# A change to a kernel

A Trainium2 kernel in raw Bass. Each change is traced through the code before it is run; then its result is given, and at the end why.

## The inputs

From the reference program:

~~~python
kernel_name = 'mk_xattn_ffn_d1_seqx_r4_f2c84f'
~~~

The reference program's inputs, by name, type and shape:

~~~text
x: float32 [1, 2048, 256]
ctx_768: float32 [1, 1601, 192]
L0_xattn_Wq: float32 [256, 1024]
L0_xattn_Wk: float32 [192, 1024]
L0_xattn_Wv: float32 [192, 1024]
L0_xattn_Wo: float32 [1024, 256]
L0_xattn_bo: float32 [256]
L0_ffn_router_w: float32 [8, 256]
L0_ffn_w1: float32 [8, 256, 1024]
L0_ffn_b1: float32 [8, 1024]
L0_ffn_w2: float32 [8, 1024, 256]
L0_ffn_b2: float32 [8, 256]
~~~

## The kernel

This version passes the check below. Parts that the changes do not touch are left out, as marked.

~~~python
from contextlib import ExitStack
import concourse.bass as bass
from concourse import mybir
ALU = mybir.AluOpType
ACT = mybir.ActivationFunctionType
AX = mybir.AxisListType
F32 = mybir.dt.float32
F32R = mybir.dt.float32r
BF16 = mybir.dt.bfloat16
I32 = mybir.dt.int32
U32 = mybir.dt.uint32
P = 128
# ... lines 13 to 282 left out
                act.activation(std[:], mv[:, :, 1], ACT.Sqrt, bias=eps[:, 0:1]).then_inc(s_std, 1)
                for j in range(len(ct), NTJ):
                    for n in proj_before(j):
                        proj_hi(n)
                    hi(j)
                for n in range(NPJ, 2 * NPJ):
                    proj_hi(n)
                for kt in range(KT):
                    if kt == 2:
                        act.wait_ge(s_diff, 1)
                        act.activation(G.d_hi[0][:, 0:S.DIFF], kf[:, 0:S.DIFF], ACT.Copy).then_inc(s_diff_hi, 1)
                    act.wait_ge(s_v, 2 * kt + 1)
                    if kt >= VS:
                        act.wait_ge(s_vst[kt % VS], 16 * (kt // VS))
                    act.activation(v_slot[kt % VS][:, 0:512], ps[4 + (2 * kt) % 4][:], ACT.Copy).then_inc(s_vev[0], 1)
            @block.tensor
            def _(pe):
                def product(bank, terms):
                    for i, (a, b) in enumerate(terms):
                        last = pe.matmul(bank, a, b, start=(i == 0), stop=(i == len(terms) - 1))
                    return last
                def proj(n):
                    if n >= NPJ:
                        pe.wait_ge(s_stlo, n - NPJ + 1)
                    if n < NPJ:
                        hi, lo, cols = w_hi[0], w_lo[0], slice(n * S.KC, (n + 1) * S.KC)
                        terms = [(hi[:, 0, 0:P], G.c1_hi[:, cols]), (hi[:, 0, 0:P], G.c1_lo[:, cols]), (lo[:, 0, 0:P], G.c1_hi[:, cols]),
                                 (hi[:, 1, 0:P], G.c2[:, cols]), (lo[:, 1, 0:P], G.c2[:, cols])]
                    else:
                        hi, lo, cols = w_hi[1], w_lo[1], slice((n - NPJ) * S.QC, (n - NPJ + 1) * S.QC)
                        terms = [(w[:, k, 0:P], xt[:, k, cols]) for w, xt in ((hi, G.xt_hi), (hi, G.xt_lo), (lo, G.xt_hi))
                                 for k in range(KD)]
                    product(ps[4 + n % 4][:, 0:width(n)], terms).then_inc(s_proj, 1)
                pe.wait_ge(s_id, 2)
                pe.wait_ge(s_c, 64)
                for j, (src, tiles, k) in enumerate(tjobs):
                    if j == len(ct):
                        pe.wait_ge(s_lo, len(ct))
                        pe.wait_ge(s_whi, 1)
                        pe.wait_ge(s_wlo, 1)
                        for n in range(NPJ):
                            proj(n)
                    if j >= 4:
                        pe.wait_ge(s_lo, j - 3)
                    if src == "x":
                        pe.wait_ge(s_xn, tiles[-1] + 1)
                    buf = x_in if src == "x" else c_in
                    for i, t in enumerate(tiles):
                        last = pe.transpose(ps[j % 4][:, i * P:(i + 1) * P], buf[:, t, k * P:(k + 1) * P], ident[:])
                    last.then_inc(s_ps, 1)
                pe.wait_ge(s_lo, NTJ)
                pe.wait_ge(s_whi, 2)
                pe.wait_ge(s_wlo, 2)
                for n in range(NPJ, 2 * NPJ):
                    proj(n)
                pe.wait_ge(s_whi, 3)
                pe.wait_ge(s_wlo, 3)
                for j, (kt, half) in enumerate(vjobs):
                    if j < 4:
                        pe.wait_ge(s_stlo, NPJ + j + 1)
                    else:
                        pe.wait_ge(s_vev[half], kt - 1)
                    keys = slice(kt * P, (kt + 1) * P)
                    cols = slice(half * 512, half * 512 + 512)
                    product(ps[4 + j % 4][:], [(c[:, keys], w[:, k, cols]) for c, w, k in (
                        (G.c1_hi, w_hi[2], 0), (G.c1_lo, w_hi[2], 0), (G.c1_hi, w_lo[2], 0), (G.c2, w_hi[2], 1),
                        (G.c2, w_lo[2], 1))]).then_inc(s_v, 1)
                    for r in rough_after(j):
                        for hd in range(2):
                            if r == 0:
                                pe.wait_ge(s_stlo, 2 * NPJ)
                            else:
                                pe.wait_ge(G.rough_used[hd], r)
                            rough_scores(S, G, pe, ps[hd], 0, hd, 0, r)
UNITS = 4
LAG = 2
RING = 4
DVE_TILES = (2, 3, 7, 11, 12)
POOL_TILES = (0, 1, 4, 5, 6, 8, 9, 10)
GROUPS = ((0,), (1, 2), (3, 4), (5, 6), (7, 8), (9, 10), (11, 12))
# ... lines 363 to 370 stand in the diff
MAHEAD = 4
PROJ_JOBS = len(PROJ_PLACES)
def wait_for(eng, s, count):
    if not (isinstance(count, int) and count <= 0):
        eng.wait_ge(s, count)
def tile_summed(t):
    tiles = DVE_TILES if t in DVE_TILES else POOL_TILES
    return t in DVE_TILES, max(tiles.index(t), 1)
def rough_job(u, s, last):
    ahead = 1 if s < MJOBS - MAHEAD else 2
    if last and u + ahead >= UNITS:
        return None
    return (s + MAHEAD) % MJOBS, ahead
def phase_attention(nc, S, A, G, sem):
    KT, DH, NP, UQ, QC, KC = S.KT, S.DH, S.NP, S.UQ, S.QC, S.KC
    HP = P // 2
    SLOTS = UNITS * KT
    SCALE = float(DH) ** -0.5
    NMU = 2 * S.QT
    ND, NPL = len(DVE_TILES) - 1, len(POOL_TILES) - 1
    assert SLOTS % RING == 0 and KT == MJOBS == GROUPS[-1][-1] + 1 and UNITS == S.QB
    with ExitStack() as ctx:
        def sb(name, shape, dt=F32):
            return ctx.enter_context(nc.sbuf_tensor(name, shape, dt))
        wq_s = sb("wq_s", [P, 4, P], F32R)
        wk_s = sb("wk_s", [P, 4, P], F32R)
        probs = G.x_in[:].rearrange("p t d -> p (t d)").rearrange("p (r q) -> p r q", r=RING)
        acc_d = sb("acc_d", [P, UQ])
        acc_p = sb("acc_p", [P, 2, UQ])
        den_sb = G.den_sb
        den_c, rec_c = G.den_c, G.rec_c
        mx = sb("mx", [P, NMU])
        m_row = sb("m_row", [NMU, P], F32R)
        o_n = G.v_st[:, 0, :].rearrange("p (a q) -> p a q", a=2)
        o_sb, rec = G.v_st[:, 1, 0:QC], G.v_st[:, 1, QC:2 * QC]
        v0 = sb("v0", [P, NP * S.D])
        v = [v0[:, 0:KT * P].rearrange("p (t d) -> p t d", d=P), sb("v1", [P, KT, P])[:]]
        wo_in = v0[:].rearrange("p (h d) -> p h d", d=S.D)
        k1 = sb("k1", [P, 3, S.NKP], F32R)
        kw = sb("kw", [P, 2 * P + KC])
        kept = sb("kept", [P, 2, S.MC])
        for n, x in enumerate((G.k_hi, G.d_hi, G.d_lo)):
            x.append(k1[:, n, :])
        k_hi, d_hi, d_lo, q_hi, q_lo = G.k_hi, G.d_hi, G.d_lo, G.q_hi, G.q_lo
        ps_s = ctx.enter_context(nc.psum_tensor("ps_s", [P, 2, 2 * QC], F32))
        ps_m = ctx.enter_context(nc.psum_tensor("ps_m", [P, 2, QC], F32))
        ps_o = ctx.enter_context(nc.psum_tensor("ps_o", [P, QC], F32))
        ps_x = ctx.enter_context(nc.psum_tensor("ps_x", [P, QC], F32))
        w_loaded, v_loaded = sem("w_loaded"), [sem(f"v_loaded{b}") for b in range(2)]
        mrow_placed = sem("mrow_placed")
        o_stored = [sem(f"o_stored{b}") for b in range(2)]
        den_moved, rec_stored, rec_placed = sem("den_moved"), sem("rec_stored"), sem("rec_placed")
        scores_ready, exp_done, pv_done = sem("scores_ready"), sem("exp_done"), sem("pv_done")
        rough_ready, rough_used = G.rough_ready, G.rough_used
        max_ready, maxt_ready, mrow_ready = (sem(n) for n in ("max_ready", "maxt_ready", "mrow_ready"))
        proj_ready, stage_hi, stage_lo = sem("proj_ready"), sem("stage_hi"), sem("stage_lo")
        first_lo, diff_done, diff_hi_done, diff_lo_done = (sem(n) for n in ("first_lo", "diff_done", "diff_hi_done", "diff_lo_done"))
        tail_kept = sem("tail_kept")
        kept_made, kept_read = sem("kept_made"), sem("kept_read")
        summed_dve, summed_pool = sem("summed_dve"), sem("summed_pool")
        joined = sem("joined")
        wo_loaded, wo_hi_done, wo_split = sem("wo_loaded"), sem("wo_hi_done"), sem("wo_split")
        den_ready, den_copied, rec_ready, o_copied, o_ready = sem("den_ready"), sem("den_copied"), sem("rec_ready"), sem("o_copied"), sem("o_ready")
        def x_wait(pe, p, u, s, last):
            first = isinstance(p, int) and p == 0
            users = [((a, DEN_SLOT), den_copied, UNITS * p + a) for a in range(1 if first else 0, UNITS)]
            users += [((a, MROW_SLOT), mrow_ready, UNITS * p + a + 2) for a in range(UNITS)]
            users += [(at, stage_lo, proj_count(p, n) + 1) for n, at in enumerate(PROJ_PLACES) if proj_here(n, first, last)]
            users = [((-1, MROW_SLOT), mrow_ready, UNITS * p + 1)] + [x for x in users if x[0] < (u, s)]
            at, copied, count = max(users, key=lambda x: x[0])
            pe.wait_ge(copied, count)
        def used_count(unit, j, hd):
            if hd == 0:
                return unit * MJOBS + j
            read = j - sum(k < j for k in KEPT)
            return MJOBS + (MJOBS - len(KEPT)) * (unit - 1) + read if not (isinstance(unit, int) and unit == 0) else j
        def pe_rough(pe, b, c, j, unit, heads=(0, 1)):
            for hd in heads:
                if hd and (j - 1) % MJOBS in KEPT:
                    pe.wait_ge(kept_made, kept_count((j - 1) % MJOBS, unit if j else unit - 1) + 1)
# ... lines 451 to 695 left out
        def act_pair(act, p, b, first=False, last=False):
# ... lines 697 to 710 left out
            def copies(u, s):
# ... lines 712 to 721 left out
                if (u, s) in DIFF_HI and not last:
                    act_diff(act, DIFF_HI.index((u, s)), 1 - b, p)
# ... lines 724 to 763 left out
        def pool_pair(pool, p, b, first=False, last=False):
            for u in range(UNITS):
# ... lines 766 to 768 left out
                for k in range(NPL):
# ... lines 770 to 774 left out
                    if (u, k) in DIFF_LO and not last:
                        pool_diff_lo(pool, DIFF_LO.index((u, k)), 1 - b, p)
# ... lines 777 to 1090 left out
        before = sb("before", [P, P], BF16)
# ... lines 1092 to 1597 left out
~~~

## The check

Each version is built for the chip and then run in the instruction-level simulator with its race detector on. The run must end, and the outputs must be finite and agree with the reference within bounds. A version can fail by a data race, a semaphore race, a deadlock, NaN or inf, wrong values, a read of memory that it has not written, or a refusal by the build. The simulator fills memory that was never written with NaN and refuses most reads of bytes that still belong to an earlier tile. The race detector takes semaphore waits and drains, with what follows from them, as order. Queue order serves between TensorE's matmuls and transposes, except in the row-tile case below; on another engine it does not order a compute instruction's write after an earlier compute instruction's read, whatever the distance. It also counts as data races, when nothing orders them, two engines on one PSUM bank and 32-partition quadrant, reads included; two matmuls from different row tiles of one tiling mode into one bank and quadrant; and two Pool instructions in which different Q7 cores both read or both write the same 16 partitions, the cores being counted from each operand's start partition. A wait on an engine's compute instruction covers its earlier compute instructions. Most reads of SBUF or PSUM bytes last written under another tensor's name are refused, padding included.

## Change 1, to the kernel above

~~~diff
--- before.py
+++ after.py
@@ -363,8 +363,8 @@
 PROJ_PLACES = tuple((u, s) for u in range(UNITS) for s in (2, 8))
 PROJ_BLOCKS = (("q", 3), ("k", 0), ("q", 0), ("k", 1), ("k", 2), ("k", 3), ("q", 1), ("q", 2))
 DIFF_POOL = ((1, 0), (1, 5), (2, 0), (2, 5))
-DIFF_HI = ((1, 4), (1, 10), (2, 4), (2, 12))
-DIFF_LO = ((1, 2), (1, 6), (2, 2), (3, 0))
+DIFF_HI = ((1, 4), (1, 12), (2, 4), (2, 12))
+DIFF_LO = ((1, 2), (1, 7), (2, 2), (2, 7))
 DIFF_KEEP = ((1, 8), (2, 0), (2, 8))
 DEN_SLOT, MROW_SLOT = 4, 10
 MAX_SLOT, REC_SLOT, NORM_ADD = 9, 7, 6
~~~

### Trace

1. The diff has one hunk with two changed constants.
- `DIFF_HI`: entry 1 goes from (1, 10) to (1, 12). It places the ScalarE call `act_diff(act, 1, 1 - b, p)` in unit 1. By the phase A analogue it rounds a difference chunk into `d_hi`, and it touches `diff_hi_done`, `diff_done` and the `d_hi` buffer.
- `DIFF_LO`: entry 1 goes from (1, 6) to (1, 7), and entry 3 from (3, 0) to (2, 7). It places the Pool call `pool_diff_lo(pool, i, 1 - b, p)`, which touches `d_lo`, `diff_lo_done` and a wait on ScalarE's result.
- No shape, bank, name or semaphore is added.

2. Are the new places reached at all? The Pool loop is `for k in range(NPL)` with `NPL = len(POOL_TILES) - 1`. `POOL_TILES = (0, 1, 4, 5, 6, 8, 9, 10)` has 8 entries, so NPL = 7 and k runs 0..6. The test is `if (u, k) in DIFF_LO and not last:`. Old pairs (1, 2), (1, 6), (2, 2), (3, 0) all have k ≤ 6. New pairs (1, 7) and (2, 7) have k = 7, outside the range.

3. Is there some second path that handles k = 7? The lines 766 to 768 and 770 to 774 left out stand before the test; 777 onward is left out too, so a trailing test for `k == NPL` could stand there. The printed test sits inside the k loop, and before the change no entry had k = 7, so a special tail call keyed on (u, 7) would have had no use in the passing version. From the printed loop, u = 1 emits index 0 only (k = 2) and u = 2 emits index 2 only (k = 2). Indices 1 and 3 are never emitted.

4. What depends on them? Phase A gives the pattern: `act.activation(G.d_hi[0]...).then_inc(s_diff_hi, 1)`. In the pair loop `diff_lo_done` is the counter for the four low parts of the next pair. With four calls per pair, a consumer for pair p+1 waits for a count proportional to 4. With two calls, the semaphore reaches only half. The waiting lines, in 451 to 695 or 1092 on, are left out, so the exact count is not visible; `assert`s printed do not cover `DIFF_LO`.

5. Trace of the first trips on Pool, unit 1: k = 0, 1 sums; k = 2 emits `pool_diff_lo(..., 0, ...)`; k = 3..6 emits no low part; the unit ends. Unit 2: k = 2 emits index 2. Unit 3: k = 0 formerly index 3, now nothing. So `diff_lo_done` gains 2 rather than 4 per pair, provided the helper increments once per call, as its name and the per-index call suggest. If index 2 waits for ScalarE by a static count (index-based), it still completes.

6. If the wait were counted some other way, two of the four chunks of `d_lo` for the next pair would go unwritten: that would read `k1[:, 2, :]` unwritten, or stale data from an earlier pair. The `G.d_lo` list has two buffers, of which `k1` is never filled by phase A in the printed lines. So the alternative to a deadlock is a read of never-written bytes or wrong values. A waiting TensorE that counts four increments is the likelier form, as a cross-engine semaphore wait is what orders Pool's write before the matmul read; the Trainium skill's hang page names an unsatisfiable set of semaphore waits as a usual cause of a kernel-level hang.

7. `DIFF_HI` (1, 12): is slot 12 reached? `KT == MJOBS == GROUPS[-1][-1] + 1` gives KT = 13, slots 0..12, and (2, 12) was already used in the passing code. The test `if (u, s) in DIFF_HI and not last` sits in `copies(u, s)`, whose callers are left out. Since (2, 12) works through the same function and `DIFF_HI.index` gives 1, the call is reached if `copies` is called uniformly over units, which the left-out lines must decide. It follows `DIFF_POOL` (1, 5) and precedes (2, 4), so index order is kept: 4, 12 of unit 1, then 4, 12 of unit 2.

8. Would the delayed high part alone cause a cycle? The old low index 1 was at (1, 6), paired with high at (1, 10); moving the high part to slot 12 explains the intended shift of the low part to a later tile, but k = 7 is one past the last loop trip. The high move itself adds lateness, not a loss.

9. Weighing. The certain fact is that low parts 1 and 3 are never issued, on every schedule. The first consequence is that a wait for the full `diff_lo_done` count in the next pair is never met, so TensorE stops and the others pile up behind it. Less likely is a read of unwritten `d_lo` bytes, or wrong values, if the wait does not count all four. The forecast is a hang.

Verdict before the run: it deadlocks (chance of passing: 4 in 100).

### Result

The version deadlocked.

~~~text
DeadlockException: Deadlock detected!
simulate(): machine quiescent with 13 timeline(s) still parked — deadlock:
  Core 0: ACT waits for PL, PL waits for ACT.
  The program has branches, so an instruction said to be still to come may never run.
  Core 0: ACT is stuck at I-5477 (Activation, kernel.py:548): diff_lo_done (Sem164) is 1 and must be >= 2. PL I-9648 (TensorTensor, kernel.py:545) would add 1, but comes 7 instructions after I-9637, where PL is stuck; 4 more instructions would add to it.
  Core 0: PL is stuck at I-9637 (EventSemaphore, just before kernel.py:637): exp_done (Sem153) is 27 and must be >= 28. ACT I-5484 (Activation, kernel.py:709) would add 1, but comes 4 instructions after I-5477, where ACT is stuc
~~~

## Trying a fix

Steps 2 and 3 found it: `DIFF_LO` entries (1, 7) and (2, 7) are unreachable. ACT, likely at `DIFF_KEEP` (2, 0), needs `diff_lo_done` 2 and sees 1; Pool, at `exp_done` 27, needs 28 from ACT's later exp. Both parts need reachable trips: k = 6.

~~~diff
--- before.py
+++ after.py
@@ -365,5 +365,5 @@
 DIFF_POOL = ((1, 0), (1, 5), (2, 0), (2, 5))
 DIFF_HI = ((1, 4), (1, 12), (2, 4), (2, 12))
-DIFF_LO = ((1, 2), (1, 7), (2, 2), (2, 7))
+DIFF_LO = ((1, 2), (1, 6), (2, 2), (2, 6))
 DIFF_KEEP = ((1, 8), (2, 0), (2, 8))
 DEN_SLOT, MROW_SLOT = 4, 10
~~~

With k = 6 all four low parts are issued, in index order, and the second precedes Pool's wait for `exp_done` 28. The new risk is Pool waiting at tile 10 for a high part at slot 12. With `RING` 4, exps through slot 12 need sums only through tile 8, so no cycle shows. Entry 3 now falls in unit 2 rather than at (3, 0); it has the same spacing as entry 1, but left-out waits could still object. Chance of passing: 86 in 100.

The patched version passed the check.

The run confirms that four reachable low parts end the deadlock; the patched version was not run on a chip. The patch cures the fault and keeps the later high part at (1, 12). It gives up k = 7, which is no trip of the loop, for both low parts, and entry 1 returns to its old place. Index 3 could also return to (3, 0). `DIFF_KEEP` as the waiter, and the ring reasoning, are guesses at left-out lines.

## Why change 1 failed

The deciding rule is the code's loop bound: `range(NPL)` ends one trip before the entries placed at 7, and a membership test that never matches drops its call without an error. Before the change every `DIFF_LO` entry lay within that range, so each increment had a trip that issued it. A chip would hang too (not run): the hang page of the Trainium skill names unsatisfiable semaphore waits as a cause.

The trace in hindsight. The forecast was right. Step 2 decided it: `k` runs 0..6, so (1, 7) and (2, 7) are never issued.

Step 9 is false in "a wait for the full `diff_lo_done` count in the next pair is never met, so TensorE stops": ACT stops first, on a count of 2 and not the full count, likely within the same pair. Step 5's "it still completes", said conditionally of index 2, is not borne out: Pool is stuck before it.

Step 6's choice of TensorE as the likelier waiter is false too. Step 4's consumer in the next pair and step 6's alternatives were guesses over left-out lines, and the run stopped before it could test them. The doubt of steps 7 and 8 about (1, 12) is settled as far as the check goes: the patched version keeps it and passes.

To carry over. When a placement table is matched against loop indices, check every new entry against the loop's bound, because an entry past the last trip drops its call and its semaphore increment silently. Then look for the first wait that counts that increment, on any engine and within the same pass.
